# A change to a kernel

A Trainium2 kernel in Tile for eight cores. Each change is traced through the code before it is run; then its result is given, and at the end why.

## The inputs

From the reference program:

~~~python
kernel_name = 'mk_perceiver_d1_seqx_r2_6fbb17'
~~~

The reference program's inputs, by name, type and shape, before any split over the cores:

~~~text
x: bfloat16 [4, 128, 512]
ctx_1024: bfloat16 [4, 2048, 512]
L0_xattn_w_proj: bfloat16 [512, 512]
L0_xattn_b_proj: bfloat16 [512]
L0_attn_norm_w: bfloat16 [512]
L0_attn_W_in: bfloat16 [512, 192]
L0_attn_b_in: bfloat16 [192]
L0_attn_W_x: bfloat16 [64, 64]
L0_attn_b_x: bfloat16 [64]
L0_attn_W_dt: bfloat16 [64, 64]
L0_attn_b_dt: bfloat16 [64]
L0_attn_W_out: bfloat16 [64, 512]
L0_attn_b_out: bfloat16 [512]
L0_ffn_gate_w: bfloat16 [8, 512]
L0_ffn_gate_bias: bfloat16 [8]
L0_ffn_w1: bfloat16 [8, 512, 512]
L0_ffn_w3: bfloat16 [8, 512, 512]
L0_ffn_w2: bfloat16 [8, 512, 512]
L0_ffn_sw1: bfloat16 [1024, 512]
L0_ffn_sw3: bfloat16 [1024, 512]
L0_ffn_sw2: bfloat16 [512, 1024]
~~~

## The kernel

This version passes the check below. Lines that stand in the diff are not repeated here, as marked.

~~~python
import concourse.bass as bass
from concourse import mybir
from concourse.masks import make_identity
BF, F32 = mybir.dt.bfloat16, mybir.dt.float32
AF = mybir.ActivationFunctionType
ALU = mybir.AluOpType
G8 = [list(range(8))]
CB = ("core_a", "core_b")
C8 = ("core_a", "core_b", "hbm")
def input_shard_spec():
    return {
        "x": (CB, None, None),
        "ctx_1024": (CB, None, "hbm"),
        "L0_ffn_w1": (C8, None, None),
        "L0_ffn_w3": (C8, None, None),
        "L0_ffn_w2": (C8, None, None),
        "L0_ffn_sw1": ("hbm", None),
        "L0_ffn_sw3": ("hbm", None),
        "L0_ffn_sw2": (None, "hbm"),
    }
def kernel(tc, ins, outs):
    nc = tc.nc
    x, ctx = ins["x"], ins["ctx_1024"]
    pid = nc.partition_id()
    half = pid % 2
    SC = float(32.0 ** -0.5)
# ... lines 27 to 37 stand in the diff
                                in_=ctx[0, p * 512:(p + 1) * 512, :].rearrange("(c p) d -> p c d", p=128))
        winT = T([128, 1, 512], BF, "winT")
# ... lines 40 to 236 stand in the diff
                        nc.tensor.matmul(ps[:, i, :], lhsT=wT[n][:, c, i * 128:(i + 1) * 128], rhs=x3[:, :, c, :],
                                         start=(c == 0), stop=(c == 3))
            ss = T([128, 4, 128], BF, "ss")
# ... lines 240 to 286 stand in the diff
                                         start=(c == 0), stop=(c == 3))
# ... lines 288 to 318 stand in the diff
~~~

## The check

Each version is built for the chip and then run in the instruction-level simulator with its race detector on. The run must end, and the outputs must be finite and agree with the reference within bounds. A version can fail by a data race, a semaphore race, a deadlock, NaN or inf, wrong values, a read of memory that it has not written, or a refusal by the build. The simulator fills memory that was never written with NaN and refuses most reads of bytes that still belong to an earlier tile. Tile gives a tile its slot at its first write; tiles of one tag take their slots in the order in which the code first writes them, while other ready work may be reordered; a deadlock over slots is found when the kernel is built. The race detector takes semaphore waits and drains, with what follows from them, as order. Queue order serves between TensorE's matmuls and transposes, except in the row-tile case below; on another engine it does not order a compute instruction's write after an earlier compute instruction's read, whatever the distance. It also counts as data races, when nothing orders them, two engines on one PSUM bank and 32-partition quadrant, reads included; two matmuls from different row tiles of one tiling mode into one bank and quadrant; and two Pool instructions in which different Q7 cores both read or both write the same 16 partitions, the cores being counted from each operand's start partition. A wait on an engine's compute instruction covers its earlier compute instructions. Most reads of SBUF or PSUM bytes last written under another tensor's name are refused, padding included.

## Change 1, to the kernel above

~~~diff
--- before.py
+++ after.py
@@ -27,11 +27,16 @@
     with tc.sbuf_pool(name="w", bufs=1) as wp, tc.psum_pool(name="psM", bufs=1) as psM:
         def T(shape, dt, name):
             return wp.tile(shape, dt, name=name)
+        def _rsqrt(nc, out, eps, v, m):
+            nc.gpsimd.tensor_scalar(out, eps, v, None, ALU.add)
+            nc.gpsimd.tensor_tensor(out, out, m, ALU.pow)
+        ident = T([128, 128], BF, "ident")
+        make_identity(nc, ident[:])
         xt = T([128, 512], BF, "xt")
         nc.scalar.dma_start(out=xt[:], in_=x[0, :, :])
         kT = T([128, 2, 2048], BF, "kT")
-        for p in range(4):
-            nc.sync.dma_start_transpose(out=kT[:, :, p * 512:(p + 1) * 512], in_=ctx[0, p * 512:(p + 1) * 512, :])
+        for a, b in ((0, 512), (512, 1024), (1024, 2048)):
+            nc.sync.dma_start_transpose(out=kT[:, :, a:b], in_=ctx[0, a:b, :])
         vn = T([128, 16, 256], BF, "vn")
         for p in range(4):
             nc.gpsimd.dma_start(out=vn[:, 4 * p:4 * p + 4, :],
@@ -40,197 +45,306 @@
         nc.sync.dma_start_transpose(out=winT[:], in_=ins["L0_attn_W_in"][:, 0:128])
         wpT = T([128, 4, 512], BF, "wpT")
         nc.sync.dma_start_transpose(out=wpT[:], in_=ins["L0_xattn_w_proj"][:, :])
-        names = ("sw1", "sw3", "w1", "w3", "w2", "sw2")
         wT = {}
-        for n in names:
+        for n in ("sw1", "sw3", "w1", "w3", "w2", "sw2"):
             wT[n] = T([128, 4, 512], BF, n + "T")
             src = ins["L0_ffn_" + n]
             src = src[0, :, :] if n[0] == "w" else src[:, :]
             nc.sync.dma_start_transpose(out=wT[n][:], in_=src)
-        wg = T([128, 4, 64], BF, "wg")
-        nc.gpsimd.dma_start(out=wg[:], in_=ins["L0_attn_W_in"][:, 128:192].rearrange("(c p) f -> p c f", p=128))
-        wxd = T([128, 64], BF, "wxd")
-        nc.gpsimd.dma_start(out=wxd[0:64, :], in_=ins["L0_attn_W_x"][:, :])
-        nc.gpsimd.dma_start(out=wxd[64:128, :], in_=ins["L0_attn_W_dt"][:, :])
-        wdt0 = T([64, 64], BF, "wdt0")
-        nc.gpsimd.dma_start(out=wdt0[:], in_=ins["L0_attn_W_dt"][:, :])
-        nw = T([128, 4], BF, "nw")
-        nc.gpsimd.dma_start(out=nw[:], in_=ins["L0_attn_norm_w"][:].rearrange("(c p) -> p c", p=128))
-        binc = T([64, 3], BF, "binc")
-        nc.gpsimd.dma_start(out=binc[:], in_=ins["L0_attn_b_in"][:].rearrange("(c p) -> p c", p=64))
-        bxd = T([64, 2], BF, "bxd")
-        nc.gpsimd.dma_start(out=bxd[:, 0:1], in_=ins["L0_attn_b_x"][:].rearrange("(p c) -> p c", c=1))
-        nc.gpsimd.dma_start(out=bxd[:, 1:2], in_=ins["L0_attn_b_dt"][:].rearrange("(p c) -> p c", c=1))
-        wor = T([64, 512], BF, "wor")
-        nc.gpsimd.dma_start(out=wor[:], in_=ins["L0_attn_W_out"][:, :])
-        woA = T([65, 512], BF, "woA")
-        nc.gpsimd.dma_start(out=woA[64:65, :], in_=ins["L0_attn_b_out"][:].rearrange("(o d) -> o d", o=1))
-        gwn = T([8, 512], BF, "gwn")
-        nc.gpsimd.dma_start(out=gwn[:], in_=ins["L0_ffn_gate_w"][:, :])
-        gbb = T([64, 8], BF, "gbb")
-        nc.gpsimd.dma_start(out=gbb[:], in_=ins["L0_ffn_gate_bias"][:].partition_broadcast(64))
-        bpb = T([128, 512], BF, "bpb")
-        nc.gpsimd.dma_start(out=bpb[:], in_=ins["L0_xattn_b_proj"][:].partition_broadcast(128))
-        idd = T([128, 256], BF, "idd")
-        make_identity(nc, idd[:, 0:128])
-        nc.gpsimd.tensor_copy(idd[:, 128:256], idd[:, 0:128])
-        ident = idd[:, 0:128]
-        perm = T([128, 128], BF, "perm")
-        nc.vector.tensor_copy(perm[:], idd[:, bass.ds(half * 64, 128)])
-        eps5 = T([128, 1], F32, "eps5")
-        nc.vector.memset(eps5[:], 1e-5)
-        ec = T([128, 8], F32, "ec")
-        nc.vector.memset(ec[:], 2.718281828459045)
+        epsP = T([128, 2], F32, "epsP")
+        nc.vector.memset(epsP[:, 0:1], 1e-5)
+        nc.vector.memset(epsP[:, 1:2], 1e-13)
         mh = T([128, 2], F32, "mh")
         nc.vector.memset(mh[:], -0.5)
-        va = T([128, 16, 8, 33], BF, "va")
-        nc.gpsimd.memset(va[:, :, :, 32:33], 1.0)
         qbd = T([128, 2, 4, 128], BF, "qbd")
         nc.vector.memset(qbd[:], 0.0)
-        yT = T([65, 128], BF, "yT")
-        nc.vector.memset(yT[64:65, :], 1.0)
+        va = T([128, 16, 8, 33], BF, "va")
+        nc.vector.memset(va[:, :, :, 32:33], 1.0)
         st = T([128, 6], F32, "st")
         mv = T([128, 2], F32, "mv")
         nc.vector.bn_stats(st[:], xt[:])
         nc.vector.bn_aggr(mv[:], st[:])
-        lnv = T([128, 1], F32, "lnv")
-        nc.scalar.activation(lnv[:], mv[:, 1:2], AF.Ln, bias=eps5[:])
         rs = T([128, 1], F32, "rs")
-        nc.scalar.activation(rs[:], lnv[:], AF.Exp, scale=-0.5)
+        _rsqrt(nc, rs[:], epsP[:, 0:1], mv[:, 1:2], mh[:, 0:1])
         xq = T([128, 256], BF, "xq")
         nc.vector.tensor_scalar(xq[:], xt[:, bass.ds(half * 256, 256)], mv[:, 0:1], rs[:], ALU.subtract, ALU.mult)
         for g in range(2):
-            tq = psM.tile([128, 128], BF, name="tq", tag=("m2" if g else "m"))
-            nc.tensor.transpose(tq[:], xq[:, g * 128:(g + 1) * 128], ident)
+            tq = psM.tile([128, 128], BF, name="tq", tag="b%d" % (1 + g))
+            nc.tensor.transpose(tq[:], xq[:, g * 128:(g + 1) * 128], ident[:])
             for h in range(4):
                 eng = nc.vector.tensor_copy if h % 2 else nc.scalar.copy
                 eng(qbd[32 * h:32 * h + 32, g, h, :], tq[32 * h:32 * h + 32, :])
         for p in range(4):
             nc.vector.tensor_copy(va[:, 4 * p:4 * p + 4, :, 0:32],
                                   vn[:, 4 * p:4 * p + 4, :].rearrange("p c (h d) -> p c h d", h=8))
-        with tc.psum_pool(name="psS", bufs=3) as psS:
-            O = psM.tile([128, 8, 33], F32, name="O", tag="m")
+        gq = nc.gpsimd
+        wg = T([128, 4, 64], BF, "wg")
+        gq.dma_start(out=wg[:], in_=ins["L0_attn_W_in"][:, 128:192].rearrange("(c p) f -> p c f", p=128))
+        wxd = T([128, 64], BF, "wxd")
+        gq.dma_start(out=wxd[0:64, :], in_=ins["L0_attn_W_x"][:, :])
+        gq.dma_start(out=wxd[64:128, :], in_=ins["L0_attn_W_dt"][:, :])
+        nw = T([128, 4], BF, "nw")
+        gq.dma_start(out=nw[:], in_=ins["L0_attn_norm_w"][:].rearrange("(c p) -> p c", p=128))
+        wpn = T([128, 4, 512], BF, "wpn")
+        gq.dma_start(out=wpn[:], in_=ins["L0_xattn_w_proj"][:, :].rearrange("(c p) e -> p c e", p=128))
+        bpb = T([128, 512], BF, "bpb")
+        gq.dma_start(out=bpb[:], in_=ins["L0_xattn_b_proj"][:].partition_broadcast(128))
+        binu = T([128, 1], BF, "binu")
+        gq.dma_start(out=binu[:], in_=ins["L0_attn_b_in"][0:128].rearrange("(p c) -> p c", c=1))
+        brw = T([1, 192], BF, "brw")
+        gq.dma_start(out=brw[:, 0:64], in_=ins["L0_attn_b_x"][:].rearrange("(o d) -> o d", o=1))
+        gq.dma_start(out=brw[:, 64:128], in_=ins["L0_attn_b_dt"][:].rearrange("(o d) -> o d", o=1))
+        gq.dma_start(out=brw[:, 128:192], in_=ins["L0_attn_b_in"][128:192].rearrange("(o d) -> o d", o=1))
+        wor = T([65, 512], BF, "wor")
+        gq.dma_start(out=wor[0:64, :], in_=ins["L0_attn_W_out"][:, :])
+        gq.dma_start(out=wor[64:65, :], in_=ins["L0_attn_b_out"][:].rearrange("(o d) -> o d", o=1))
+        gwn = T([8, 512], BF, "gwn")
+        gq.dma_start(out=gwn[:], in_=ins["L0_ffn_gate_w"][:, :])
+        gbb = T([128, 8], BF, "gbb")
+        gq.dma_start(out=gbb[:], in_=ins["L0_ffn_gate_bias"][:].partition_broadcast(128))
+        def scores(sc, c, stop=True):
+            for g in range(2):
+                nc.tensor.matmul(sc[:, g * 512:(g + 1) * 512], lhsT=kT[:, g, c * 128:(c + 1) * 128],
+                                 rhs=qbd[:, g, :, :].rearrange("p h t -> p (h t)"), start=True, stop=stop)
+        def pv(O, P, c):
+            for h in range(8):
+                nc.tensor.matmul(O[:, h, :], lhsT=P[:, h * 128:(h + 1) * 128], rhs=va[:, c, h, :],
+                                 start=(c == 0 and h == 0), stop=(c == 15), skip_group_check=True)
+        On = T([128, 8, 32], BF, "On")
+        rec = T([128, 8, 1], F32, "rec")
+        def normalise(O):
+            nc.vector.reciprocal(rec[:], O[:, :, 32:33])
+            nc.vector.tensor_tensor(On[:], O[:, :, 0:32], rec[:].to_broadcast([128, 8, 32]), ALU.mult)
+        with tc.psum_pool(name="psS", bufs=2) as psS:
+            O = psM.tile([128, 8, 33], F32, name="O", tag="b0")
             for c in range(16):
                 sc = psS.tile([128, 1024], F32, name="sc")
-                for g in range(2):
-                    nc.tensor.matmul(sc[:, g * 512:(g + 1) * 512], lhsT=kT[:, g, c * 128:(c + 1) * 128],
-                                     rhs=qbd[:, g, :, :].rearrange("p h t -> p (h t)"), start=True, stop=True)
+                scores(sc, c)
                 P = wp.tile([128, 1024], BF, name="P", bufs=3)
                 nc.scalar.activation(P[:], sc[:], AF.Exp, scale=SC)
-                for h in range(8):
-                    nc.tensor.matmul(O[:, h, :], lhsT=P[:, h * 128:(h + 1) * 128], rhs=va[:, c, h, :],
-                                     start=(c == 0 and h == 0), stop=(c == 15), skip_group_check=True)
-            wf = T([128, 4, 3, 64], BF, "wf")
-            for c in range(4):
-                pu = psM.tile([128, 64], F32, name="pu", tag="m2")
-                nc.tensor.matmul(pu[:], lhsT=winT[0:64, 0, c * 128:(c + 1) * 128], rhs=wxd[0:64, :], start=True, stop=True)
-                nc.vector.tensor_scalar(wf[:, c, 0, :], pu[:], nw[:, c:c + 1], None, ALU.mult)
-                pd = psM.tile([128, 64], F32, name="pd", tag="m2")
-                nc.tensor.matmul(pd[:], lhsT=winT[64:128, 0, c * 128:(c + 1) * 128], rhs=wxd[64:128, :], start=True, stop=True)
-                nc.vector.tensor_scalar(wf[:, c, 1, :], pd[:], nw[:, c:c + 1], None, ALU.mult)
-                nc.vector.tensor_scalar(wf[:, c, 2, :], wg[:, c, :], nw[:, c:c + 1], None, ALU.mult)
-            bc = T([64, 3], F32, "bc")
-            pb = psM.tile([64, 2], F32, name="pb", tag="m2")
-            nc.tensor.matmul(pb[:, 0:1], lhsT=wxd[0:64, :], rhs=binc[:, 0:1], start=True, stop=True)
-            nc.tensor.matmul(pb[:, 1:2], lhsT=wdt0[:], rhs=binc[:, 1:2], start=True, stop=True)
-            nc.vector.tensor_tensor(bc[:, 0:2], pb[:], bxd[:], ALU.add)
-            nc.vector.tensor_scalar(bc[:, 1:2], bc[:, 1:2], 0.5, None, ALU.mult)
-            nc.vector.tensor_scalar(bc[:, 2:3], binc[:, 2:3], 0.5, None, ALU.mult)
-            nc.gpsimd.tensor_scalar(woA[0:64, :], wor[:], 0.25, None, ALU.mult)
+                pv(O, P, c)
+            nrm = T([128, 16, 8], F32, "nrm")
+            for p in range(4):
+                sq = wp.tile([128, 1024], BF, name="sq", bufs=2)
+                vv = vn[:, 4 * p:4 * p + 4, :].rearrange("p c d -> p (c d)")
+                nc.vector.tensor_tensor(sq[:], vv, vv, ALU.mult)
+                nc.vector.tensor_reduce(nrm[:, 4 * p:4 * p + 4, :].rearrange("p c h -> p (c h)"),
+                                        sq[:].rearrange("p (g d) -> p g d", d=32), mybir.AxisListType.X, ALU.add)
+            qs = T([128, 256], BF, "qs")
+            nc.vector.tensor_tensor(qs[:], xq[:], xq[:], ALU.mult)
+            qn = T([128, 8], F32, "qn")
+            nc.vector.tensor_reduce(qn[:], qs[:].rearrange("p (g d) -> p g d", d=32), mybir.AxisListType.X, ALU.add)
+            mxs = T([128, 2], BF, "mxs")
+            nc.vector.reduce_max(mxs[:, 0:1], nrm[:].rearrange("p c h -> p (c h)"), axis=mybir.AxisListType.X)
+            nc.vector.reduce_max(mxs[:, 1:2], qn[:], axis=mybir.AxisListType.X)
+            pg = psM.tile([1, 2, 128], F32, name="pg", tag="b3")
+            for j in range(2):
+                nc.tensor.matmul(pg[:, j, :], lhsT=mxs[:, j:j + 1], rhs=ident[:], start=True, stop=True)
+            g2 = T([1, 2], F32, "g2")
+            nc.vector.reduce_max(g2[:], pg[:], axis=mybir.AxisListType.X)
+            gp = T([1, 1], F32, "gp")
+            nc.vector.tensor_tensor(gp[:], g2[:, 0:1], g2[:, 1:2], ALU.mult)
+            flag = T([1, 1], mybir.dt.int32, "flag")
+            nc.vector.tensor_scalar(flag[:], gp[:], float(32 * 75.0 ** 2), None, ALU.is_le)
+            wf = T([128, 4, 192], BF, "wf")
+            for c in range(4):
+                pu = psM.tile([128, 2, 64], F32, name="pu", tag="b3")
+                for j in range(2):
+                    nc.tensor.matmul(pu[:, j, :], lhsT=winT[64 * j:64 * j + 64, 0, c * 128:(c + 1) * 128],
+                                     rhs=wxd[64 * j:64 * j + 64, :], start=True, stop=True)
+                nc.vector.tensor_scalar(wf[:, c, 0:64], pu[:, 0, :], nw[:, c:c + 1], None, ALU.mult)
+                nc.vector.tensor_scalar(wf[:, c, 64:128], pu[:, 1, :], nw[:, c:c + 1], 0.5, ALU.mult, ALU.mult)
+                nc.vector.tensor_scalar(wf[:, c, 128:192], wg[:, c, :], nw[:, c:c + 1], 0.5, ALU.mult, ALU.mult)
+            on5 = T([128, 128], BF, "on5")
+            nc.vector.memset(on5[:], 1.0 / 512)
+            cm = psM.tile([128, 192], F32, name="cm", tag="b3")
+            for c in range(4):
+                nc.tensor.matmul(cm[:], lhsT=on5[:], rhs=wf[:, c, :], start=(c == 0), stop=(c == 3))
+            cms = T([128, 192], F32, "cms")
+            nc.vector.tensor_copy(cms[:], cm[:])
+            wfc = T([128, 4, 193], BF, "wfc")
+            nc.vector.memset(wfc[:, :, 192:193], 1.0 / 512)
+            nc.vector.tensor_tensor(wfc[:, :, 0:192], wf[:], cms[:].unsqueeze(1).to_broadcast([128, 4, 192]), ALU.subtract)
+            M = T([128, 4, 193], BF, "M")
+            for k in range(4):
+                pm = psM.tile([128, 193], F32, name="pm", tag="b3")
+                for c in range(4):
+                    nc.tensor.matmul(pm[:], lhsT=wpn[:, c, k * 128:(k + 1) * 128], rhs=wfc[:, c, :],
+                                     start=(c == 0), stop=(c == 3))
+                nc.vector.tensor_copy(M[:, k, :], pm[:])
+            bro = psM.tile([1, 2, 64], F32, name="bro", tag="b3")
+            for j in range(2):
+                nc.tensor.matmul(bro[:, j, :], lhsT=binu[64 * j:64 * j + 64, :], rhs=wxd[64 * j:64 * j + 64, :], start=True, stop=True)
+            brow = T([1, 192], F32, "brow")
+            nc.vector.tensor_tensor(brow[:, 0:128], bro[:].rearrange("p a b -> p (a b)"), brw[:, 0:128], ALU.add)
+            nc.vector.tensor_copy(brow[:, 128:192], brw[:, 128:192])
+            nc.vector.tensor_scalar(brow[:, 64:192], brow[:, 64:192], 0.5, None, ALU.mult)
+            bhl = T([1, 2, 192], BF, "bhl")
+            nc.vector.tensor_copy(bhl[:, 0, :], brow[:])
+            nc.vector.tensor_tensor(bhl[:, 1, :], brow[:], bhl[:, 0, :], ALU.subtract)
+            one = T([1, 128], BF, "one")
+            nc.vector.memset(one[:], 1.0)
             xb = T([128, 512], F32, "xb")
             nc.gpsimd.tensor_tensor(xb[:], xt[:], bpb[:], ALU.add)
+            xbb = T([128, 512], BF, "xbb")
+            xbm = T([128, 1], F32, "xbm")
+            nc.vector.tensor_copy(xbb[:], xb[:])
+            nc.vector.reduce_sum(xbm[:], xb[:], axis=mybir.AxisListType.X)
+            nc.vector.tensor_scalar(xbm[:], xbm[:], 1.0 / 512, None, ALU.mult)
+            xbc = T([128, 512], BF, "xbc")
+            nc.vector.tensor_scalar(xbc[:], xb[:], xbm[:], None, ALU.subtract)
+            wm = T([128, 4], F32, "wm")
+            nc.vector.reduce_sum(wm[:], wpT[:], axis=mybir.AxisListType.X)
+            nc.vector.tensor_scalar(wm[:], wm[:], 1.0 / 512, None, ALU.mult)
+            wpc = T([128, 4, 512], BF, "wpc")
+            for k in range(4):
+                nc.vector.tensor_scalar(wpc[:, k, :], wpT[:, k, :], wm[:, k:k + 1], None, ALU.subtract)
+            xbT = T([128, 4, 128], BF, "xbT")
+            tx = psM.tile([128, 4, 128], BF, name="tx", tag="b3")
+            for c in range(4):
+                nc.tensor.transpose(tx[:, c, :], xbb[:, c * 128:(c + 1) * 128], ident[:])
+            nc.vector.tensor_copy(xbT[:], tx[:])
+            ppre = psM.tile([128, 193], F32, name="ppre", tag="b2")
+            for c in range(4):
+                nc.tensor.matmul(ppre[:], lhsT=xbT[:, c, :], rhs=wfc[:, c, :], start=(c == 0), stop=False, skip_group_check=True)
+            x1c = psM.tile([128, 512], F32, name="x1c", tag="b1")
+            nc.tensor.matmul(x1c[:], lhsT=ident[:], rhs=xbc[:], start=True, stop=False, skip_group_check=True)
+            wos = T([65, 2], F32, "wos")
+            nc.vector.memset(wos[0:64, 1:2], 0.25)
+            nc.vector.memset(wos[64:65, 1:2], 1.0)
+            nc.vector.reduce_sum(wos[:, 0:1], wor[:], axis=mybir.AxisListType.X)
+            nc.vector.tensor_scalar(wos[:, 0:1], wos[:, 0:1], 1.0 / 512, None, ALU.mult)
+            woc = T([65, 513], BF, "woc")
+            nc.vector.tensor_scalar(woc[:, 0:512], wor[:], wos[:, 0:1], wos[:, 1:2], ALU.subtract, ALU.mult)
+            nc.vector.tensor_scalar(woc[:, 512:513], wos[:, 0:1], wos[:, 1:2], None, ALU.mult)
+            yT = T([65, 128], BF, "yT")
+            nc.vector.memset(yT[64:65, :], 1.0)
             gwT = T([128, 4, 8], BF, "gwT")
-            for c in range(4):
-                pg = psM.tile([128, 8], BF, name="pg", tag="m2")
-                nc.tensor.transpose(pg[:], gwn[:, c * 128:(c + 1) * 128], idd[0:8, 0:8])
-                nc.vector.tensor_copy(gwT[:, c, :], pg[:])
-            rec = T([128, 8, 1], F32, "rec")
-            nc.vector.reciprocal(rec[:], O[:, :, 32:33])
-            On = T([128, 8, 32], BF, "On")
-            nc.vector.tensor_tensor(On[:], O[:, :, 0:32], rec[:].to_broadcast([128, 8, 32]), ALU.mult)
-            tO = psM.tile([128, 2, 128], BF, name="tO", tag="m2")
+            pw = psM.tile([128, 4, 8], BF, name="pw", tag="b3")
+            for c in range(4):
+                nc.tensor.transpose(pw[:, c, :], gwn[:, c * 128:(c + 1) * 128], ident[0:8, 0:8])
+            nc.vector.tensor_copy(gwT[:], pw[:])
+            perm = T([128, 128], BF, "perm")
+            nc.vector.tensor_copy(perm[:, 0:64], ident[:, bass.ds(half * 64, 64)])
+            nc.vector.tensor_copy(perm[:, 64:128], ident[:, bass.ds((pid + 1) % 2 * 64, 64)])
+            pz2 = T([128, 2, 128], BF, "pz2")
+            nc.vector.memset(pz2[:], 0.0)
+            nc.vector.tensor_copy(pz2[:, 0, 0:64], perm[:, 0:64])
+            nc.vector.tensor_copy(pz2[:, 1, 64:128], perm[:, 0:64])
+            ec = T([128, 8], F32, "ec")
+            nc.vector.memset(ec[:], 2.718281828459045)
+            normalise(O)
+            safe = nc.values_load(flag[:], min_val=0, max_val=1)
+            with tc.If(safe == 0, preferred_fallthrough_block=False):
+                mxp = T([128, 8, 4], F32, "mxp")
+                for g in range(2):
+                    for h in range(4):
+                        for kc in range(4):
+                            sn = psS.tile([128, 512], F32, name="sn", tag="sc")
+                            nc.tensor.matmul(sn[:], lhsT=qbd[:, g, h, :], rhs=kT[:, g, kc * 512:(kc + 1) * 512], start=True, stop=True)
+                            nc.vector.reduce_max(mxp[:, 4 * g + h, kc:kc + 1], sn[:], axis=mybir.AxisListType.X)
+                mxb = T([128, 8], BF, "mxb")
+                nc.vector.reduce_max(mxb[:], mxp[:], axis=mybir.AxisListType.X)
+                tm = psM.tile([8, 128], BF, name="tm", tag="b3")
+                nc.tensor.transpose(tm[:], mxb[:], ident[:])
+                mxr = T([8, 8, 128], BF, "mxr")
+                nc.vector.tensor_copy(mxr[:, 0, :], tm[:])
+                for h in range(1, 8):
+                    nc.vector.tensor_copy(mxr[:, h, :], mxr[:, 0, :])
+                nc.vector.tensor_tensor(mxr[:], mxr[:], ident[0:8, 0:8].unsqueeze(2).to_broadcast([8, 8, 128]), ALU.mult)
+                neg = T([8, 128], BF, "neg")
+                nc.vector.memset(neg[:], -1.0)
+                O2 = psM.tile([128, 8, 33], F32, name="O2", tag="b0")
+                for c in range(16):
+                    s2 = psS.tile([128, 1024], F32, name="s2", tag="sc")
+                    scores(s2, c, stop=False)
+                    for g in range(2):
+                        nc.tensor.matmul(s2[:, g * 512:(g + 1) * 512], lhsT=neg[:],
+                                         rhs=mxr[:, 4 * g:4 * g + 4, :].rearrange("p h t -> p (h t)"), start=False, stop=True)
+                    P2 = wp.tile([128, 1024], BF, name="P2", bufs=2)
+                    nc.scalar.activation(P2[:], s2[:], AF.Exp, scale=SC)
+                    pv(O2, P2, c)
+                normalise(O2)
+            tO = psM.tile([128, 2, 128], BF, name="tO", tag="b3")
             for j in range(2):
-                nc.tensor.transpose(tO[:, j, :], On[:, 4 * j:4 * j + 4, :].rearrange("p h d -> p (h d)"), ident)
+                nc.tensor.transpose(tO[:, j, :], On[:, 4 * j:4 * j + 4, :].rearrange("p h d -> p (h d)"), ident[:])
             oT = T([128, 256], BF, "oT")
             nc.vector.tensor_copy(oT[:], tO[:].rearrange("p a b -> p (a b)"))
+        def bcast(dst, src, **kw):
+            with tc.collective(replica_groups=G8, shared_outs=[dst], sems=1) as cc:
+                (r,) = cc.sems
+                n = cc.remote_dma_broadcast_einops(dst, src, remote_sem=r, **kw)
+                cc.wait_inc(r, n, acquire=[dst])
         evO = T([128, 8, 256], BF, "evO")
-        with tc.collective(replica_groups=G8, shared_outs=[evO[:]], sems=1) as cc:
-            (r,) = cc.sems
-            n = cc.remote_dma_broadcast_einops(evO[:], oT[:], remote_sem=r, repeat="R p f -> S p R f")
-            cc.wait_inc(r, n, acquire=[evO[:]])
-        with tc.psum_pool(name="psF", bufs=1) as psF:
-            def stats(src, tag):
-                s = T([128, 6], F32, "st" + tag)
-                m = T([128, 2], F32, "mv" + tag)
-                nc.vector.bn_stats(s[:], src)
-                nc.vector.bn_aggr(m[:], s[:])
-                return m
-            pp = psM.tile([128, 512], F32, name="pp", tag="m")
+        bcast(evO[:], oT[:], repeat="R p f -> S p R f")
+        with tc.psum_pool(name="psF", bufs=2) as psF:
+            def oTk(k):
+                return evO[:, bass.ds((pid // 2) * 2 + k // 2, 1), (k % 2) * 128:(k % 2) * 128 + 128].rearrange("p o t -> p (o t)")
             for k in range(4):
-                nc.tensor.matmul(pp[:], lhsT=evO[:, bass.ds((pid // 2) * 2 + k // 2, 1), (k % 2) * 128:(k % 2) * 128 + 128].rearrange("p o t -> p (o t)"),
-                                 rhs=wpT[:, k, :], start=(k == 0), stop=(k == 3))
-            x1 = T([128, 512], F32, "x1")
-            nc.vector.tensor_tensor(x1[:], pp[:], xb[:], ALU.add)
-            m1 = stats(x1[:], "1")
-            ve = T([128, 2], F32, "ve")
-            nc.vector.tensor_scalar(ve[:, 0:1], m1[:, 1:2], 1e-5, None, ALU.add)
-            nc.vector.tensor_scalar(ve[:, 1:2], m1[:, 1:2], 1.0 + 1e-8, 1e-13, ALU.mult, ALU.add)
+                nc.tensor.matmul(x1c[:], lhsT=oTk(k), rhs=wpc[:, k, :], start=False, stop=(k == 3), skip_group_check=True)
+            for k in range(4):
+                nc.tensor.matmul(ppre[:], lhsT=oTk(k), rhs=M[:, k, :], start=False, stop=(k == 3), skip_group_check=True)
+            RS = float(512.0 ** -0.5)
+            junk = T([128, 512], BF, "junk")
+            v1 = T([128, 1], F32, "v1")
+            nc.scalar.activation(junk[:], x1c[:], AF.Square, scale=RS, accum_out=v1[:])
+            x1b = T([128, 512], BF, "x1b")
+            nc.vector.tensor_copy(x1b[:], x1c[:])
             r1 = T([128, 2], F32, "r1")
-            nc.gpsimd.tensor_tensor(r1[:], ve[:], mh[:], ALU.pow)
-            xn = T([128, 512], BF, "xn")
-            nc.vector.tensor_scalar(xn[:], x1[:], m1[:, 0:1], r1[:, 1:2], ALU.subtract, ALU.mult)
-            sA = T([128, 2], F32, "sA")
-            nc.gpsimd.tensor_scalar(sA[:, 0:1], r1[:, 0:1], 1.0, None, ALU.add)
-            nc.gpsimd.tensor_tensor(sA[:, 1:2], m1[:, 0:1], r1[:, 0:1], ALU.mult)
-            nc.gpsimd.tensor_scalar(sA[:, 1:2], sA[:, 1:2], -1.0, None, ALU.mult)
-            xs = T([128, 512], F32, "xs")
-            nc.scalar.activation(xs[:], x1[:], AF.Identity, bias=sA[:, 1:2], scale=sA[:, 0:1])
-            tn = psM.tile([128, 4, 128], BF, name="tn", tag="m2")
-            for c in range(4):
-                nc.tensor.transpose(tn[:, c, :], xn[:, c * 128:(c + 1) * 128], ident)
-            xnT = T([128, 4, 128], BF, "xnT")
-            nc.vector.tensor_copy(xnT[:, 0:2, :], tn[:, 0:2, :])
-            nc.scalar.copy(xnT[:, 2:4, :], tn[:, 2:4, :])
-            pT = psM.tile([64, 3, 128], F32, name="pT", tag="m")
+            _rsqrt(nc, r1[:], epsP[:], v1[:], mh[:, 0:2])
+            pps = T([128, 193], BF, "pps")
+            nc.scalar.copy(pps[:], ppre[:])
+            mo = T([128, 1], F32, "mo")
+            nc.scalar.copy(mo[:], ppre[:, 192:193])
+            dr1 = T([128, 128], BF, "dr1")
+            nc.vector.tensor_scalar(dr1[:], ident[:], r1[:, 1:2], None, ALU.mult)
+            drA = T([128, 128], BF, "drA")
+            nc.vector.scalar_tensor_tensor(drA[:], ident[:], r1[:, 0:1], ident[:], ALU.mult, ALU.add)
+            pT = psM.tile([64, 3, 128], F32, name="pT", tag="b3")
             for s in range(3):
-                for c in range(4):
-                    nc.tensor.matmul(pT[:, s, :], lhsT=wf[:, c, s, :], rhs=xnT[:, c, :], start=(c == 0), stop=(c == 3))
+                for j in range(2):
+                    nc.tensor.matmul(pT[:, s, :], lhsT=bhl[:, j, s * 64:(s + 1) * 64], rhs=one[:], start=(s == 0 and j == 0), stop=False,
+                                     skip_group_check=True)
+            for s in range(3):
+                nc.tensor.matmul(pT[:, s, :], lhsT=pps[:, s * 64:(s + 1) * 64], rhs=dr1[:], start=False, stop=True,
+                                 skip_group_check=True)
             Tt = T([64, 3, 128], F32, "Tt")
-            for s in range(3):
-                nc.scalar.activation(Tt[:, s, :], pT[:, s, :], AF.Tanh, bias=bc[:, s:s + 1], scale=1.0 if s == 0 else 0.5)
+            nc.scalar.activation(Tt[:, 0:2, :], pT[:, 0:2, :], AF.Tanh)
+            nc.scalar.activation(Tt[:, 2, :], pT[:, 2, :], AF.Tanh)
+            aa = T([64, 128], F32, "aa")
+            nc.gpsimd.tensor_scalar(aa[:], Tt[:, 1, :], -0.5, 0.5, ALU.mult, ALU.add)
             b2 = T([64, 128], F32, "b2")
             nc.vector.scalar_tensor_tensor(b2[:], Tt[:, 1, :], 1.0, Tt[:, 0, :], ALU.add, ALU.mult)
-            aa = T([64, 128], F32, "aa")
-            nc.vector.tensor_scalar(aa[:], Tt[:, 1, :], -0.5, 0.5, ALU.mult, ALU.add)
             h2 = T([64, 128], F32, "h2")
             nc.vector.tensor_tensor_scan(h2[:], aa[:], b2[:], 0.0, ALU.mult, ALU.add)
             nc.vector.scalar_tensor_tensor(yT[0:64, :], Tt[:, 2, :], 1.0, h2[:], ALU.add, ALU.mult)
-            po = psM.tile([128, 512], F32, name="po", tag="m2")
-            nc.tensor.matmul(po[:], lhsT=yT[:], rhs=woA[:], start=True, stop=True)
-            x2 = T([128, 512], F32, "x2")
-            nc.vector.tensor_tensor(x2[:], po[:], xs[:], ALU.add)
-            x2b = T([128, 512], BF, "x2b")
-            nc.gpsimd.tensor_copy(x2b[:], x2[:])
-            m2 = stats(x2[:], "2")
-            ve2 = T([128, 1], F32, "ve2")
-            nc.vector.tensor_scalar(ve2[:], m2[:, 1:2], 1e-5, None, ALU.add)
+            x2c = psM.tile([128, 512], F32, name="x2c", tag="b0")
+            nc.tensor.matmul(x2c[:], lhsT=drA[:], rhs=x1b[:], start=True, stop=False)
+            nc.tensor.matmul(x2c[:], lhsT=yT[:], rhs=woc[:, 0:512], start=False, stop=True)
+            pmo = psM.tile([128, 1], F32, name="pmo", tag="b2")
+            nc.tensor.matmul(pmo[:], lhsT=yT[:], rhs=woc[:, 512:513], start=True, stop=True)
+            v2 = T([128, 1], F32, "v2")
+            nc.scalar.activation(junk[:], x2c[:], AF.Square, scale=RS, accum_out=v2[:])
+            x2cb = T([128, 512], BF, "x2cb")
+            nc.vector.tensor_copy(x2cb[:], x2c[:])
             r2 = T([128, 1], F32, "r2")
-            nc.gpsimd.tensor_tensor(r2[:], ve2[:], mh[:, 0:1], ALU.pow)
-            x3n = T([128, 512], BF, "x3n")
-            nc.vector.tensor_scalar(x3n[:], x2[:], m2[:, 0:1], r2[:], ALU.subtract, ALU.mult)
-            t3 = psM.tile([128, 4, 128], BF, name="t3", tag="m")
-            for c in range(4):
-                nc.tensor.transpose(t3[:, c, :], x3n[:, c * 128:(c + 1) * 128], perm[:])
+            _rsqrt(nc, r2[:], epsP[:, 0:1], v2[:], mh[:, 0:1])
+            dr2 = T([128, 128], BF, "dr2")
+            nc.vector.tensor_scalar(dr2[:], perm[:], r2[:], None, ALU.mult)
+            t3 = psM.tile([128, 4, 128], F32, name="t3", tag="b1")
+            for c in range(4):
+                nc.tensor.matmul(t3[:, c, :], lhsT=x2cb[:, c * 128:(c + 1) * 128], rhs=dr2[:], start=True, stop=True)
             x3 = T([128, 2, 4, 64], BF, "x3")
             nc.vector.tensor_copy(x3[:, 0, :, :], t3[:, :, 0:64])
             nc.scalar.copy(x3[:, 1, :, :], t3[:, :, 64:128])
+            mo2 = T([128, 1], F32, "mo2")
+            nc.vector.tensor_tensor(mo2[:], pmo[:], mo[:], ALU.add)
+            x2b = T([128, 512], BF, "x2b")
+            nc.scalar.activation(x2b[:], x2c[:], AF.Identity, bias=mo2[:])
             ev3 = T([128, 8, 256], BF, "ev3")
-            with tc.collective(replica_groups=G8, shared_outs=[ev3[:]], sems=1) as cc:
-                (r,) = cc.sems
-                n = cc.remote_dma_broadcast_einops(ev3[:], x3[:, 0, :, :].rearrange("p c t -> p (c t)"), remote_sem=r, repeat="R p f -> S p R f")
-                cc.wait_inc(r, n, acquire=[ev3[:]])
-            s1 = psF.tile([128, 4, 128], F32, name="s1", tag="a", bufs=2)
-            s3 = psF.tile([128, 4, 128], F32, name="s3", tag="b", bufs=2)
+            bcast(ev3[:], x3[:, 0, :, :].rearrange("p c t -> p (c t)"), repeat="R p f -> S p R f")
+            s1 = psF.tile([128, 4, 128], F32, name="s1", tag="a")
+            s3 = psF.tile([128, 4, 128], F32, name="s3", tag="b")
             for ps, n in ((s1, "sw1"), (s3, "sw3")):
                 for i in range(4):
                     for c in range(4):
@@ -240,47 +354,48 @@
             nc.scalar.activation(ss[:], s1[:], AF.Silu)
             hs = T([128, 4, 128], BF, "hs")
             nc.vector.tensor_tensor(hs[:], s3[:], ss[:], ALU.mult)
-            pz = psF.tile([128, 512], F32, name="pz", tag="y", bufs=2)
+            pz = psM.tile([128, 512], F32, name="pz", tag="b2")
             for i in range(4):
                 nc.tensor.matmul(pz[:], lhsT=hs[:, i, :], rhs=wT["sw2"][:, i, :], start=(i == 0), stop=(i == 3))
-            zo = T([64, 512], BF, "zo")
-            zp = T([64, 512], BF, "zp")
-            nc.scalar.copy(zo[:], pz[0:64, :])
-            nc.vector.tensor_copy(zp[:], pz[64:128, :])
-            evZ = T([64, 8, 512], BF, "evZ")
-            with tc.collective(replica_groups=G8, shared_outs=[evZ[:]], sems=1) as cc:
-                (r,) = cc.sems
-                n = cc.remote_dma_broadcast_einops(evZ[:], zp[:], remote_sem=r, repeat="R p f -> S p R f")
-                cc.wait_inc(r, n, acquire=[evZ[:]])
-            pl = psM.tile([64, 8], F32, name="pl", tag="m2")
-            for c in range(4):
-                nc.tensor.matmul(pl[:], lhsT=x3[:, 0, c, :], rhs=gwT[:, c, :], start=(c == 0), stop=(c == 3))
-            mx = T([64, 1], F32, "mx")
+            zo = T([128, 256], BF, "zo")
+            zp = T([128, 256], BF, "zp")
+            for z, o in ((zp, 64), (zo, 0)):
+                nc.scalar.copy(z[0:64, :], pz[o:o + 64, 0:256])
+                nc.vector.tensor_copy(z[64:128, :], pz[o:o + 64, 256:512])
+            evZ = T([128, 8, 256], BF, "evZ")
+            bcast(evZ[:], zp[:], repeat="R p f -> S p R f")
+            pl = psM.tile([128, 8], F32, name="pl", tag="b3")
+            xd = T([128, 4, 2, 64], BF, "xd")
+            for j in range(2):
+                nc.gpsimd.tensor_copy(xd[:, :, j, :], x3[:, 0, :, :])
+            for c in range(4):
+                nc.tensor.matmul(pl[:], lhsT=xd[:, c, :, :].rearrange("p a b -> p (a b)"), rhs=gwT[:, c, :], start=(c == 0), stop=(c == 3))
+            mx = T([128, 1], F32, "mx")
             nc.vector.reduce_max(mx[:], pl[:], axis=mybir.AxisListType.X)
-            lg = T([64, 8], F32, "lg")
+            lg = T([128, 8], F32, "lg")
             nc.vector.tensor_scalar(lg[:], pl[:], mx[:], None, ALU.subtract)
-            eg = T([64, 8], F32, "eg")
-            nc.gpsimd.tensor_tensor(eg[:], ec[0:64, :], lg[:], ALU.pow)
-            sg = T([64, 1], F32, "sg")
+            eg = T([128, 8], F32, "eg")
+            nc.gpsimd.tensor_tensor(eg[:], ec[:], lg[:], ALU.pow)
+            sg = T([128, 1], F32, "sg")
             nc.vector.reduce_sum(sg[:], eg[:], axis=mybir.AxisListType.X)
-            rg = T([64, 1], F32, "rg")
+            rg = T([128, 1], F32, "rg")
             nc.vector.reciprocal(rg[:], sg[:])
-            sco = T([64, 8], F32, "sco")
+            sco = T([128, 8], F32, "sco")
             nc.vector.tensor_scalar(sco[:], eg[:], rg[:], None, ALU.mult)
-            sb = T([64, 8], F32, "sb")
+            sb = T([128, 8], F32, "sb")
             nc.vector.tensor_tensor(sb[:], sco[:], gbb[:], ALU.add)
-            top = T([64, 8], F32, "top")
+            top = T([128, 8], F32, "top")
             nc.vector.max(top[:], sb[:])
-            gt = T([64, 8], F32, "gt")
+            gt = T([128, 8], F32, "gt")
             nc.vector.scalar_tensor_tensor(gt[:], sb[:], top[:, 1:2], sco[:], ALU.is_ge, ALU.mult)
-            dg = T([64, 8, 64], BF, "dg")
-            nc.vector.tensor_tensor(dg[:], idd[0:64, 0:64].unsqueeze(1).to_broadcast([64, 8, 64]),
-                                    gt[:].unsqueeze(2).to_broadcast([64, 8, 64]), ALU.mult)
+            dg = T([128, 8, 128], BF, "dg")
+            for r in range(8):
+                nc.vector.tensor_scalar(dg[:, r, :], ident[:], gt[:, r:r + 1], None, ALU.mult)
             hT = T([128, 4, 512], BF, "hT")
             e3 = ev3[:].rearrange("p r (c t) -> p r c t", c=4)
             for i in range(4):
-                h1 = psF.tile([128, 512], F32, name="h1", tag="a", bufs=2)
-                h3 = psF.tile([128, 512], F32, name="h3", tag="b", bufs=2)
+                h1 = psF.tile([128, 512], F32, name="h1", tag="a")
+                h3 = psF.tile([128, 512], F32, name="h3", tag="b")
                 for ps, n in ((h1, "w1"), (h3, "w3")):
                     for c in range(4):
                         nc.tensor.matmul(ps[:], lhsT=wT[n][:, c, i * 128:(i + 1) * 128], rhs=e3[:, :, c, :],
@@ -288,31 +403,28 @@
                 sl = wp.tile([128, 512], BF, name="sl", bufs=2)
                 nc.scalar.activation(sl[:], h1[:], AF.Silu)
                 nc.vector.tensor_tensor(hT[:, i, :], h3[:], sl[:], ALU.mult)
-            ysb = T([64, 8, 512], BF, "ysb")
+            pf = psM.tile([128, 256], F32, name="pf", tag="b0")
+            nc.tensor.matmul(pf[:], lhsT=pz2[:, 0, :], rhs=x2b[:, 0:256], start=True, stop=False)
+            nc.tensor.matmul(pf[:], lhsT=pz2[:, 1, :], rhs=x2b[:, 256:512], start=False, stop=False)
+            nc.tensor.matmul(pf[:], lhsT=ident[:], rhs=zo[:], start=False, stop=False)
+            nc.tensor.matmul(pf[:], lhsT=ident[:],
+                             rhs=evZ[:, bass.ds((pid // 2) * 2 + (pid + 1) % 2, 1), :].rearrange("p o d -> p (o d)"), start=False, stop=False)
+            ysb = T([128, 8, 256], BF, "ysb")
             for k in range(4):
-                py = psF.tile([128, 512], F32, name="py", tag="y", bufs=2)
+                py = psM.tile([128, 512], F32, name="py", tag="b%d" % (1 + k % 2))
                 for i in range(4):
                     nc.tensor.matmul(py[:], lhsT=hT[:, i, k * 128:(k + 1) * 128], rhs=wT["w2"][:, i, :], start=(i == 0), stop=(i == 3))
-                nc.scalar.copy(ysb[:, 2 * k, :], py[0:64, :])
-                nc.vector.tensor_copy(ysb[:, 2 * k + 1, :], py[64:128, :])
-            yr = T([64, 8, 512], BF, "yr")
-            with tc.collective(replica_groups=G8, shared_outs=[yr[:]], sems=1) as cc:
-                (r,) = cc.sems
-                n = cc.remote_dma_broadcast_einops(yr[:], ysb[:], remote_sem=r, rearrange="R p S f -> S p R f")
-                cc.wait_inc(r, n, acquire=[yr[:]])
-            pf = psM.tile([64, 512], F32, name="pf", tag="m")
-            nc.tensor.matmul(pf[:], lhsT=perm[:, 0:64], rhs=x2b[:], start=True, stop=False)
-            nc.tensor.matmul(pf[:], lhsT=idd[0:64, 0:64], rhs=zo[:], start=False, stop=False)
-            nc.tensor.matmul(pf[:], lhsT=idd[0:64, 0:64],
-                             rhs=evZ[:, bass.ds((pid // 2) * 2 + (pid + 1) % 2, 1), :].rearrange("p o d -> p (o d)"), start=False, stop=False)
+                for j in range(2):
+                    nc.scalar.copy(ysb[0:64, 2 * k + j, :], py[64 * j:64 * j + 64, 0:256])
+                    nc.vector.tensor_copy(ysb[64:128, 2 * k + j, :], py[64 * j:64 * j + 64, 256:512])
+            yr = T([128, 8, 256], BF, "yr")
+            bcast(yr[:], ysb[:], rearrange="R p S f -> S p R f")
             for k in range(8):
                 nc.tensor.matmul(pf[:], lhsT=dg[:, k, :], rhs=yr[:, k, :], start=False, stop=(k == 7))
-            ob = T([64, 512], BF, "ob")
-            nc.vector.tensor_copy(ob[:, 0:256], pf[:, 0:256])
-            nc.scalar.copy(ob[:, 256:512], pf[:, 256:512])
-            evF = T([64, 8, 512], BF, "evF")
-            with tc.collective(replica_groups=G8, shared_outs=[evF[:]], sems=1) as cc:
-                (r,) = cc.sems
-                n = cc.remote_dma_broadcast_einops(evF[:], ob[:], remote_sem=r, repeat="R p f -> S p R f")
-                cc.wait_inc(r, n, acquire=[evF[:]])
-            nc.sync.dma_start(out=outs[0][:, :, :].flatten().rearrange("(r p d) -> p r d", r=8, p=64), in_=evF[:])
+            ob = T([128, 256], BF, "ob")
+            nc.vector.tensor_copy(ob[:], pf[:])
+            evF = T([128, 8, 256], BF, "evF")
+            bcast(evF[:], ob[:], repeat="R p f -> S p R f")
+            ov = outs[0][:, :, :].rearrange("b (h t) (e d) -> e t (b h) d", h=2, e=2)
+            for e in range(2):
+                nc.sync.dma_start(out=ov[e], in_=evF[64 * e:64 * e + 64, :, :])
~~~

### Trace

1. Inventory, in the diff's order.
 - Head: `ident` replaces `idd[:, 0:128]`; a Pool helper `_rsqrt` is added; the `kT` transposes become three pieces (0–512, 512–1024, 1024–2048).
 - Loads: `wdt0`, `binc`, `bxd` and `woA` go; `binu` [128,1], `brw` [1,192], `wpn` and a 65-row `wor` come.
 - PSUM: psM tags become b0 to b3, one bank each; psS has bufs=2 of 4 KiB; psF has tags a and b, bufs=2.
 - Scores and PV become helpers; norms `nrm` and `qn` give an int32 `flag`, with a `tc.If` fallback that recomputes the scores with a maximum taken off.
 - Weight folding: `pu` [128,2,64] in b3 replaces `pu` and `pd`; `cm`, `wfc`, `M`, `bro`, `bhl` are new.
 - Early groups `x1c` (b1) and `ppre` (b2) are opened before the exchange and closed after it.
 - The tail moves from 64 rows × 512 to 128 rows × 256: `zo`, `zp`, `evZ`, `dg`, `ysb`, `yr`, `evF`, `pf`.

2. PSUM count. psM takes 4 banks. `sc` is 1024 × 4 = 4096 bytes, two banks, times 2 bufs = 4 banks. That makes 8 of 8. After psS closes, psF takes a×2 and b×2 = 4, again 8. `sn`, with tag "sc", fits the 4 KiB slot. Space closes.

3. Slot order of b0 to b3. b1: `tq` g=0, `x1c`, `t3`, `py` k=0 and 2. b2: `tq` g=1, `ppre`, `pmo`, `pz`, `py` k=1 and 3. b0: `O`, `O2`, `x2c`, `pf`. b3: `pg`, `pu`×4, `cm`, `pm`×4, `bro`, `tx`, `pw`, `tm`, `tO`, `pT`, `pl`. Does any first write need a later read of the previous holder? `t3` needs `x1c` released, whose readers are the Square activation and the `x1b` copy, both earlier. But `x2c` in b0 lives until `x2b`, and `pf` is written after that. `pmo` follows the `pps` and `mo` reads of `ppre`. `pz` follows the `mo2` read of `pmo`. No cycle appears.

4. `pu`, first trip c=0. The lines are `nc.tensor.matmul(pu[:, j, :], lhsT=winT[64 * j:64 * j + 64, 0, c * 128:(c + 1) * 128],` with `rhs=wxd[64 * j:64 * j + 64, :], start=True, stop=True)`. For j=0 both operands start at partition 0 with 64 rows; for j=1 they start at partition 64 with 64 rows. By the Trainium skill's page on TensorE, the row position follows from where the operands start in SBUF, so the two matmuls sit in row tiles 0 and 64 of one 64-row mode.
 Output: `pu[:, 0, :]` is bytes 0–255 and `pu[:, 1, :]` bytes 256–511 of the same b3 bank, on partitions 0–127, so all four quadrants. Disjoint columns do not separate them.

5. Does anything order the pair? Both are TensorE instructions on one tile, with no reader between j=0 and j=1; the first reads of `pu` are the two `tensor_scalar` lines after the inner loop. The Trainium skill's page on PSUM says that different row tiles may not access one bank at the same time and that software must synchronise them, and it measured collisions for just this pair. Queue order is accepted between TensorE instructions only outside that case.
 Could a wait of j=1 on the DMA of `wxd[64:128, :]` serve? That waits on a DMA, not on completion of the j=0 matmul. At c=1 to c=3 even that wait is already met. The next trip's j=0 does wait for the readers of the old `pu`, so only the inner pair is open, four times over.
 The removed code shows what went: `pu` and `pd` were separate tiles with tag "m2", so `pd` waited for the read of `pu` before taking the slot. That wait disappears with the merge.

6. `bro` repeats it: `nc.tensor.matmul(bro[:, j, :], lhsT=binu[64 * j:64 * j + 64, :], rhs=wxd[64 * j:64 * j + 64, :], start=True, stop=True)`. Rows 0–63 and then 64–127 write partition 0 of one bank, quadrant 0. Formerly `wdt0` held the second matrix at partition 0, so both matmuls of `pb` used row tile 0; that tile is gone. A second unordered pair.

7. Other shared-bank groups. `pT`: `bhl` has K=1 at row 0 and `pps` has K=128; these are different tiling modes, each starting at partition 0, so not two row tiles of one mode. The flag logic: start at s=0, j=0 clears quadrants 0–1 of the bank; s=1 and s=2 with j=0 find clear bits and overwrite, and the rest add. Right sums. `x2c` has K=128 then K=65, both from partition 0. `s2` has K=128 then K=8 from partition 0. `pw` keeps K=8 at partition 0 for all four transposes. These hold.

8. `x1c` and `ppre` stay open across the exchange. Do other `start=True` matmuls hit their banks? b1 and b2 get nothing until `t3` and `pmo`, which wait for the readers. The accumulation survives.

9. New Pool code: `_rsqrt` runs `tensor_scalar` and then `tensor_tensor` in place on SBUF operands starting at partition 0, so each core reads its own 16 partitions, and Tile supplies the data wait. `xd` copies write disjoint columns from the same start partition. No PSUM operand reaches Pool: `v1`, `mv`, `Tt` and `lg` are all SBUF.

10. First writers: `yT` row 64 by memset and rows 0–63 by the last scan product; `wor` rows by two DMAs; `wos` column 1 by two memsets, column 0 by `reduce_sum`; `wfc` column 192 by memset and the rest by the subtract; `perm`, `pz2` and `brow` are fully written. `mxr` row 0 is written before it is copied to rows 1–7. No unwritten read shows.

11. Arithmetic spot checks. Halving the dt and gate columns in `wf` and `brow` replaces the Tanh scale of 0.5. `woc` carries 0.25 on rows 0–63 and 1.0 on row 64. `x1c` is centred, so its mean square is the variance; `ppre` column 192 carries the mean. These agree. `flag` is int32 [1,1] with values 0 or 1 for `values_load`; operands look legal.

12. Weighing. The build and the arithmetic show no fault on the printed lines. The `pu` pair at c=0 is met first and stands on every schedule, since no instruction between the two matmuls orders them; `bro` follows. The forecast is a data race: two row tiles of one mode writing the same PSUM bank and quadrants.

Verdict before the run: it fails with a data race (chance of passing: 5 in 100).

### Result

The version failed with a data race.

~~~text
concourse.bass_interp.WorkerRaceCondition: Worker process crashed during simulation: 1 (exit code 1), 2 (exit code 1), 3 (exit code 1), 4 (exit code 1), 5 (exit code 1), 6 (exit code 1), 7 (exit code 1), 8 (exit code 1)
Worker 1 raised bass_rust.PsumBankConflict: PSUM bank conflict (core 0): PE WRITE(pu_441) and the earlier PE WRITE(pu_441) both use PSUM bank 3, partitions 0-31, and nothing orders them: the earlier instruction is PE instruction #118 and engine PE is only synchronized with PE instructions through #96. PSUM collision: two Tensor Engine matmuls from different row tiles (stationary operands at SBUF partitions 0 and 64, tiling mode 64x128) write the same PSUM bank quadrant (partitions 0-127 and 0-127) without ordering. The PE array runs different row tiles of one tiling mode concurrently; on trn2  [cut]
Prior Instruction I-442 :  PE Matmult wait:S[DVE_88]>=50 out=[dt.float32@pu_441_set:[[128, 128], [1, 64]]] in=[dt.bfloat16@wxd_175_set:[[64, 64], [1, 64]], dt.bfloat16@winT_123_set:[[512, 64], [1, 128]]] start_tensor_calc=True stop_tensor_calc=True tile_size=(64, 128) tile_position=(0, 0) ldweights=False  update:S[PE_88]++1 layer=timed_kernel
Current Instruction I-443 :  PE Matmult wait:S[DMASW6_88]>=16 out=[dt.float32@pu_441_set+64:[[128, 128], [1, 64]]] in=[dt.bfloat16@wxd_175_set+4096:[[64, 64], [1, 64]], dt.bfloat16@winT_123_set+32768:[[512, 64], [1, 128]]] start_tensor_calc=True stop_tensor_calc=True tile_size=(64, 128) tile_position=(64, 0) ldweights=False  update:S[PE_88]++1 layer=timed_kernel
Prior Instruction Traceback:
File "kernel.py", line 153, in kernel
nc.tensor.matmul(pu[:, j, :], lhsT=winT[64 * j:64 * j + 64, 0, c * 128:(c + 1) * 128],
~~~

## Trying a fix

Steps 4 and 5 found this: I-442 and I-443 are the j=0 and j=1 writes of `pu_441`, rows 0 and 64 in mode 64x128, bank 3; PE #118 is unordered. The message is cut. Step 6's `bro` needs the same wait through a reader.

~~~diff
--- before.py
+++ after.py
@@ -149,10 +149,10 @@
             wf = T([128, 4, 192], BF, "wf")
             for c in range(4):
-                pu = psM.tile([128, 2, 64], F32, name="pu", tag="b3")
-                for j in range(2):
-                    nc.tensor.matmul(pu[:, j, :], lhsT=winT[64 * j:64 * j + 64, 0, c * 128:(c + 1) * 128],
-                                     rhs=wxd[64 * j:64 * j + 64, :], start=True, stop=True)
-                nc.vector.tensor_scalar(wf[:, c, 0:64], pu[:, 0, :], nw[:, c:c + 1], None, ALU.mult)
-                nc.vector.tensor_scalar(wf[:, c, 64:128], pu[:, 1, :], nw[:, c:c + 1], 0.5, ALU.mult, ALU.mult)
+                pu = psM.tile([128, 64], F32, name="pu", tag="b3")
+                nc.tensor.matmul(pu[:], lhsT=winT[0:64, 0, c * 128:(c + 1) * 128], rhs=wxd[0:64, :], start=True, stop=True)
+                nc.vector.tensor_scalar(wf[:, c, 0:64], pu[:], nw[:, c:c + 1], None, ALU.mult)
+                pd = psM.tile([128, 64], F32, name="pd", tag="b3")
+                nc.tensor.matmul(pd[:], lhsT=winT[64:128, 0, c * 128:(c + 1) * 128], rhs=wxd[64:128, :], start=True, stop=True)
+                nc.vector.tensor_scalar(wf[:, c, 64:128], pd[:], nw[:, c:c + 1], 0.5, ALU.mult, ALU.mult)
                 nc.vector.tensor_scalar(wf[:, c, 128:192], wg[:, c, :], nw[:, c:c + 1], 0.5, ALU.mult, ALU.mult)
             on5 = T([128, 128], BF, "on5")
@@ -173,9 +173,9 @@
                                      start=(c == 0), stop=(c == 3))
                 nc.vector.tensor_copy(M[:, k, :], pm[:])
-            bro = psM.tile([1, 2, 64], F32, name="bro", tag="b3")
+            brow = T([1, 192], F32, "brow")
             for j in range(2):
-                nc.tensor.matmul(bro[:, j, :], lhsT=binu[64 * j:64 * j + 64, :], rhs=wxd[64 * j:64 * j + 64, :], start=True, stop=True)
-            brow = T([1, 192], F32, "brow")
-            nc.vector.tensor_tensor(brow[:, 0:128], bro[:].rearrange("p a b -> p (a b)"), brw[:, 0:128], ALU.add)
+                bro = psM.tile([1, 64], F32, name="bro", tag="b3")
+                nc.tensor.matmul(bro[:], lhsT=binu[64 * j:64 * j + 64, :], rhs=wxd[64 * j:64 * j + 64, :], start=True, stop=True)
+                nc.vector.tensor_tensor(brow[:, 64 * j:64 * j + 64], bro[:], brw[:, 64 * j:64 * j + 64], ALU.add)
             nc.vector.tensor_copy(brow[:, 128:192], brw[:, 128:192])
             nc.vector.tensor_scalar(brow[:, 64:192], brow[:, 64:192], 0.5, None, ALU.mult)
~~~

Each row tile now writes its own tile of tag "b3", so the second matmul waits for the Vector read of the first, which waited for its matmul. The bank count stays 8, and each `b3` tile is read before the next one is written, so no slot cycle arises. The sums and the 0.5 factor are unchanged. The run stopped early, so a fault in the fallback or the 128-row tail may still hide; a pass is likelier. Chance of passing: 77 in 100.

The patched version passed the check.

The run confirms that `pu` and `pd`, and the two trips of `bro`, are ordered once each waits for the read before it; the pass, which is not a run on a chip, does not prove the `bro` hunk by itself. This cures the fault and gives up the merged tiles and any overlap within each pair. The second product of each pair could instead take tag "b2", idle between `tq` and `ppre`.

## Why change 1 failed

Queue order does not cover two row tiles of one tiling mode in one bank and quadrant; the check states this, and the Trainium skill's PSUM page leaves the ordering to software. Before the change, the one slot of tag "m2" in a pool with `bufs=1` kept `pd` behind the read of `pu`. On a chip such a pair could go wrong: the page reports error 1004 at 4 or more fp32 columns, and these have 64 each.

The trace in hindsight. The forecast was right. Steps 4 and 5 decided it: two row tiles, one bank, and a DMA wait that does not order the pair. The message shows that very wait on the second matmul, which settles the doubt in step 5. Step 6 named a second fault, `bro`; no run reached it unmended, and the patched version mends it as well. One slip in the inventory, step 1: the tail "moves from 64 rows × 512 to 128 rows × 256" lists `dg`, which goes from [64, 8, 64] to [128, 8, 128], that is 64 × 512 to 128 × 1024; nothing rests on it. The pass of the patched version supports the closings in steps 2, 3 and 7 to 11 in the simulator; whether the fallback arm under `tc.If` (`tm`, `O2`, `s2`, `mxr`) was taken there is not shown.

To carry over. When separate PSUM tiles are merged into one, check whether their matmuls' stationary operands start in different row tiles of one tiling mode; if so, a slot wait (as here) or separate banks kept the old tiles' writes apart, and disjoint columns of one bank do not replace that. Make the same check where one tile stays but an operand moves to another start partition, as when `wxd[64:128, :]` took the place of `wdt0` in the bias products.
